# A change to a kernel

A Trainium2 kernel in raw Bass. Each change is traced through the code before it is run; then its result is given, and at the end why.

## The inputs

From the reference program:

~~~python
kernel_name = 'mk_recurrent_d2_jaxref_r8_3ecdf3'
~~~

The reference program's inputs, by name, type and shape:

~~~text
L0_attn_hidden_states: float32 [4, 512, 256]
L0_attn_in_proj_w: float32 [256, 8512]
L0_attn_conv_w: float32 [4352, 4]
L0_attn_conv_b: float32 [4352]
L0_attn_dt_bias: float32 [64]
L0_attn_A_log: float32 [64]
L0_attn_D_param: float32 [64]
L0_attn_norm_w: float32 [4096]
L0_attn_out_proj_w: float32 [4096, 256]
L0_ffn_w_gate_up: float32 [2048, 256]
L0_ffn_w_down: float32 [256, 1024]
L1_attn_Wqkv: float32 [256, 768]
L1_attn_bqkv: float32 [768]
L1_attn_Wo: float32 [256, 256]
L1_attn_bo: float32 [256]
L1_ffn_gate: float32 [256, 32]
L1_ffn_gate_up_proj: float32 [32, 256, 192]
L1_ffn_down_proj: float32 [32, 96, 256]
~~~

## The kernel

This version passes the check below. Parts that the changes do not touch are left out, as marked.

~~~python
import concourse.bass as bass
from concourse import mybir
from contextlib import ExitStack, contextmanager
F32 = mybir.dt.float32
F32R = mybir.dt.float32r
ALU = mybir.AluOpType
ACT = mybir.ActivationFunctionType
AX = mybir.AxisListType
P = 128
BATCH, SEQ, DM = 4, 512, 256
T = BATCH * SEQ
NT = T // P
KT = DM // P
CPB = SEQ // P
HEADS, HD, NS = 64, 64, 128
DI = HEADS * HD
PAIRS = HEADS // 2
DUOS = PAIRS // 2
UNITS = 2 * BATCH
EPS = 1e-5
MASKED = -3.0e38
@contextmanager
def phase_semaphores(nc, tag):
    taken = []
    def sem(name):
        taken.append(nc.alloc_semaphore(f"{tag}_{name}"))
        return taken[-1]
# ... lines 28 to 30 left out
def split_matmuls(pe, out, w_hi, w_lo, x_hi, x_lo, seeded=False, more=False):
    n = len(w_hi)
    part = seeded or more
# ... lines 34 to 36 left out
        last = pe.matmul(out, w_lo[k], x_hi[k], start=False, stop=(k == n - 1 and not more), skip_group_check=part)
    return last
def layernorm_phase(nc, tag, x_dram, ident, xt_hi, xt_lo, x=None):
    G = 4
    PAIRT = NT // 2
    with ExitStack() as ctx:
        sb = lambda n, s, d=F32: ctx.enter_context(nc.sbuf_tensor(f"{tag}_{n}", s, d))
        sem = ctx.enter_context(phase_semaphores(nc, tag))
# ... lines 45 to 54 left out
        pt = ctx.enter_context(nc.psum_tensor(f"{tag}_pt", [P, 4, KT, 2 * P], F32))
# ... lines 56 to 120 left out
def gated_ffn_phase(nc, tag, mt, wg_dram, wu_dram, wd_dram, xt_hi, xt_lo, gate_out, router=None, residual=None):
    with ExitStack() as ctx:
        sb = lambda n, s, d=F32: ctx.enter_context(nc.sbuf_tensor(f"{tag}_{n}", s, d))
        sem = ctx.enter_context(phase_semaphores(nc, tag))
        CH = 512
# ... lines 126 to 138 left out
        pg = ctx.enter_context(nc.psum_tensor(f"{tag}_pg", [P, 2, SEQ], F32))
# ... lines 140 to 146 left out
        h_ready = sem("h_ready") if router else up_used
        h_hi_done = sem("h_hi_done")
        h_lo_done = sem("h_lo_done")
# ... lines 150 to 156 left out
        for c in range(mt // TILES):
            cols = slice(c * CH, (c + 1) * CH)
# ... lines 159 to 252 left out
        def _(act):
            def split_high(n):
# ... lines 255 to 300 left out
        def _(dve):
            def split_low(n):
# ... lines 303 to 305 left out
            def scale(b):
# ... lines 307 to 309 left out
            def add(b):
# ... lines 311 to 313 left out
            def batch(b):
                for m in range(mt):
# ... lines 316 to 325 left out
                    dve.tensor_tensor(h_lo[:, m % 2, :], h[:, m % 2, :], h_hi[:, m % 2, :].bitcast(F32), ALU.subtract)\
                       .then_inc(h_lo_done, 1)
# ... lines 328 to 330 left out
                    elif residual:
                        if m == SCALE_AT:
                            scale(b - 1)
                        if m == ADD_AT:
                            add(b - 1)
            for n in range(PER):
                split_low(n)
            batch(0)
            with dve.Fori(1, BATCH) as b:
                batch(b)
            if residual:
# ... lines 342 to 348 stand in the diff
        W = 3 * P
        w_raw = sb("w_raw", [P, KT, W])
        w_hi = sb("w_hi", [P, KT, W], F32R)
        w_lo = sb("w_lo", [P, KT, W], F32R)
        cp = sb("cp", [P, 2, 5])
        dp = sb("dp", [P, 2])
        a_neg = sb("a_neg", [P, 1])
        y = sb("y", [P, 2, SEQ])
        b_t = sb("b_t", [P, T])
        v = sb("v", [P, T // 2])
        av = sb("av", [P, T // 2])
        u = sb("u", [P, T // 2])
        z = sb("z", [P, T // 2])
# ... lines 362 to 372 stand in the diff
        whi, wlo, proj = sem("whi"), sem("wlo"), sem("proj")
        conv0, taps, bc_ready, v_ready = sem("conv0"), sem("taps"), sem("bc_ready"), sem("v_ready")
        scal, vec = sem("scal"), sem("vec")
        keep_done, tr, ev, cbd, cbe = sem("keep_done"), sem("tr"), sem("ev"), sem("cbd"), sem("cbe")
        out_c, last_out, last_in, zeroed = sem("out_c"), sem("last_out"), sem("last_in"), sem("zeroed")
# ... lines 378 to 386 stand in the diff
            sp.dma_start(cp[:, :, :], conv_bc.rearrange("(s p) n -> p s n", p=P)).then_inc(prm_in, 16)
            for rows, _ in halves:
                sp.dma_start(dp[rows, :], dt_prm).then_inc(prm_in, 16)
            sp.wait_ge(scal, SC_LAST)
            for i, (rows, _) in enumerate(halves):
                sp.dma_start(last_d[:, i * NT // 2:(i + 1) * NT // 2], last[rows, :]).then_inc(last_out, 16)
# ... lines 393 to 407 stand in the diff
            pool.wait_ge(keep_done, 1)
            pool.memset(chunks(keep[:, :])[:, :, 0:1], 0.0).then_inc(keep_done, 1)
            pool.memset(out_acc[:, :, :], 0.0).then_inc(zeroed, 1)
            pool.memset(sq_acc[:, :, :], 0.0).then_inc(zeroed, 1)
        @block.tensor
        def _(pe):
            pe.wait_ge(wlo, 1)
            for b in range(BATCH):
                xs = slice(b * SEQ, (b + 1) * SEQ)
# ... lines 417 to 423 left out
            for b in range(BATCH):
# ... lines 425 to 427 left out
                for c in range(CPB):
                    t = slice((b * CPB + c) * P, (b * CPB + c + 1) * P)
                    m = pe.transpose(pt[b % 2][:, c * P:(c + 1) * P], b_t[:, t], ident[:, :])
                m.then_inc(cbd, 1)
                for c in range(CPB):
                    t = slice((b * CPB + c) * P, (b * CPB + c + 1) * P)
                    m = pe.matmul(pt[2 + b % 2][:, c * P:(c + 1) * P], b_t[:, t], c_t[:, t], start=True, stop=True)
# ... lines 435 to 445 stand in the diff
                    m.then_inc(tr, 1)
                    n += 1
        def field(f, q, i):
            src = pt[(2 * f + q) % 4][:, :].rearrange("p (c i k e) -> p c i k e", c=CPB, i=2, e=2)[:, :, i, :, :]
            return tab[:, :, q + 2 * i, f, :, :].rearrange("p k c e -> p c k e"), src
        @block.scalar
        def _(act):
            act.wait_ge(w_in, 16)
            act.activation(w_hi[:, :, :], w_raw[:, :, :], ACT.Copy).then_inc(whi, 1)
            act.wait_ge(prm_in, 48)
            act.activation(a_neg[:, :], dp[:, 1:2], ACT.Exp).then_inc(scal, 1)
            def conv_silu(b, s):
# ... lines 458 to 461 left out
            for b in range(BATCH):
# ... lines 463 to 469 left out
                rows = halves[b // 2][0]
                act.activation(v[rows, b % 2 * SEQ:(b % 2 + 1) * SEQ], pp[2][rows, :], ACT.Identity, bias=dp[rows, 0:1])\
                   .then_inc(v_ready, 1)
                conv_silu(b, 0)
                conv_silu(b, 1)
            act.wait_ge(v_ready, BATCH)
            act.activation(av[:, :], v[:, :], ACT.Abs).then_inc(scal, 1)
            act.wait_ge(scal, SC_ABS)
            act.activation(av[:, :], av[:, :], ACT.Exp, scale=-1.0).then_inc(scal, 1)
            act.wait_ge(vec, VEC_U)
            act.activation(z[:, :], u[:, :], ACT.Ln).then_inc(scal, 1)
# ... lines 481 to 492 stand in the diff
            dve.tensor_tensor(w_lo[:, :, :], w_raw[:, :, :], w_hi[:, :, :].bitcast(F32), ALU.subtract).then_inc(wlo, 1)
            dve.wait_ge(scal, SC_AEXP)
            dve.tensor_scalar(a_neg[:, :], a_neg[:, :], -1.0, None, ALU.mult).then_inc(vec, 1)
            for b in range(BATCH):
                for s in range(2):
                    n = 2 * b + s
                    dve.wait_ge(conv0, n + 1)
                    for j in range(1, 4):
                        if j > 1:
                            dve.wait_ge(taps, 3 * n + j - 1)
                        dve.scalar_tensor_tensor(y[:, s, j:SEQ], pp[s][:, 0:SEQ - j], cp[:, s, 3 - j:4 - j],
                                                 y[:, s, j:SEQ], ALU.mult, ALU.add).then_inc(taps, 1)
            def take_b(b):
                dve.wait_ge(cbd, 2 * b + 1)
                dve.tensor_copy(b_tok[:, b * CPB:(b + 1) * CPB, :],
                                pt[b % 2][:, :].rearrange("p (c n) -> p c n", n=NS)).then_inc(cbe, 1)
# ... lines 509 to 521 left out
            dve.wait_ge(vec, VEC_D)
            dve.tensor_scalar(cum[:, :], u[:, :], 0.0, None, ALU.is_equal).then_inc(vec, 1)
            dve.wait_ge(vec, VEC_Z)
            dve.tensor_tensor(z[:, :], z[:, :], cum[:, :], ALU.add).then_inc(vec, 1)
            dve.tensor_tensor(u[:, :], u[:, :], cum[:, :], ALU.add).then_inc(vec, 1)
            dve.wait_ge(vec, VEC_DEN)
            dve.reciprocal(u[:, :], u[:, :]).then_inc(vec, 1)
            dve.tensor_tensor(z[:, :], z[:, :], av[:, :], ALU.mult).then_inc(vec, 1)
            dve.wait_ge(vec, VEC_NUM2)
            dve.tensor_tensor(z[:, :], z[:, :], u[:, :], ALU.mult).then_inc(vec, 1)
            dve.wait_ge(vec, VEC_Q)
            dve.scalar_tensor_tensor(dt_t[:, :], v[:, :], 0.0, z[:, :], ALU.max, ALU.add).then_inc(vec, 1)
            dve.wait_ge(vec, VEC_DT)
            dve.tensor_scalar(v[:, :], dt_t[:, :], a_neg[:, :], None, ALU.mult).then_inc(vec, 1)
            dve.wait_ge(vec, VEC_DA)
# ... lines 537 to 554 stand in the diff
def pipeline(eng, *stages):
    def slots(k):
        for j in range(UNITS):
            for stage, lag in stages:
                q, s = divmod(j - lag, UNITS)
                duo = k + q
                if not isinstance(k, int) or 0 <= duo < DUOS:
                    stage(duo, s)
    slots(-1)
    slots(0)
    with eng.Fori(1, DUOS - 1) as k:
        slots(k)
    slots(DUOS - 1)
    slots(DUOS)
def even(stage):
    def even_units(k, j):
        if j % 2 == 0:
            stage(k, j)
    return even_units
def odd(stage):
    def odd_units(k, j):
        if j % 2 == 1:
# ... lines 577 to 583 stand in the diff
        pb = lambda n, w=SEQ: ctx.enter_context(nc.psum_tensor(f"ssm_{n}", [P, w], F32))
        R = 4
        L = UNITS
        w_raw = sb("w_raw", [P, 2, KT, 2 * P])
        w_hi = sb("w_hi", [P, 2, KT, 2 * P], F32R)
        w_lo = sb("w_lo", [P, 2, KT, 2 * P], F32R)
# ... lines 590 to 597 stand in the diff
        sg = sb("sg", [P, L, SEQ])
        xdt = sb("xdt", [P, R, SEQ])
        xw = sb("xw", [P, 2, SEQ - P])
        S = sb("S", [P, 2, CPB - 1, P])
        t1 = sb("t1", [P, 2, SEQ - P])
        t2 = sb("t2", [P, R, SEQ])
# ... lines 604 to 621 stand in the diff
        def turn(k, j):
            return k + 1
        @block.sync
        def _(sp):
            def weights(k, j):
                if j == 0:
                    wait(sp, w_ready, 2 * k)
                    sp.dma_start(w_raw[:, :, :, :].rearrange("p e k n -> p e (k n)"),
                                 w_dram[bass.ds(2 * k, 2)].rearrange("e p n -> p e n")).then_inc(w_in, 16)
            def out_weights(k, j):
                if j == 1:
                    wait(sp, wo_ready, k)
                    sp.dma_start(wo_raw[:, :, :], wo_dram[bass.ds(2 * k, 2)].rearrange("e p n -> p e n"))\
                      .then_inc(wo_in, 16)
            def tables(k, j):
                n, b, e = N(k, j), j // 2, j % 2
                pair = 2 * k + e
                wait(sp, rec_done, 2 * (n - L))
# ... lines 640 to 649 stand in the diff
                for i in range(2):
# ... lines 651 to 657 stand in the diff
                c = slice(s * P, (s + 1) * P)
                cols = slice(j // 2 * SEQ, (j // 2 + 1) * SEQ)
                if j < 2:
                    pe.wait_ge(w_ready, 2 * k + j + 1)
                wait(pe, used, at)
                split_matmuls(pe, bank[:, :], [w_hi[:, j % 2, i, c] for i in range(KT)],
                              [w_lo[:, j % 2, i, c] for i in range(KT)], [xt_hi[:, i, cols] for i in range(KT)],
                              [xt_lo[:, i, cols] for i in range(KT)]).then_inc(done, 1)
            def project_x(k, j):
# ... lines 667 to 672 stand in the diff
                wait(pe, xdt_ready, n - 1)
                for c in range(CPB):
                    last = pe.transpose(pt[:, c * P:(c + 1) * P], xs[:, j % R, c * P:(c + 1) * P], ident[:, :])
# ... lines 676 to 707 stand in the diff
                n, e = N(k, j), j % 2
                if j == 0:
                    pe.wait_ge(wo_ready, k + 1)
                pe.wait_ge(h_lo_done, n)
                if e == 0:
                    wait(pe, oacc_done, BATCH * k + j // 2)
                for c in range(CPB):
                    cs = slice(c * P, (c + 1) * P)
# ... lines 716 to 723 stand in the diff
                if j < 2:
                    act.wait_ge(w_in, 16 * (k + 1))
                    wait(act, g_ready, UNITS * k - 1 + j)
                    act.activation(w_hi[:, j, :, :], w_raw[:, j, :, :], ACT.Copy).then_inc(w_hi_done, 1)
            def conv_first(k, j):
                n = N(k, j)
                act.wait_ge(x_ready, n)
                act.wait_ge(prm_in[j], 16 * turn(k, j))
                wait(act, xs_ready, n - 2)
                act.activation(y[:, j % 2, :], px[:, :], ACT.Identity, bias=prm[:, j, 4:5], scale=prm[:, j, 3:4])\
                   .then_inc(conv0_done, 1)
            def gate(k, j):
                n = N(k, j)
                act.wait_ge(g_ready, n)
                wait(act, h_ready, n - L)
                act.activation(sg[:, j, :], pg[:, :], ACT.Silu).then_inc(gate_done, 1)
            def conv_silu(k, j):
                n = N(k, j)
                act.wait_ge(taps_done, 3 * n)
# ... lines 743 to 755 stand in the diff
                decay(k, j, 1)
            def first_state(k, j):
# ... lines 758 to 769 stand in the diff
                wait(act, out_done, n - 2)
                act.activation(h_hi[:, j % 2, :], h[:, j % R, :], ACT.Copy).then_inc(h_hi_done, 1)
            def squares(k, j):
                n = N(k, j)
# ... lines 774 to 782 stand in the diff
                if j < 2:
# ... lines 784 to 800 stand in the diff
                for i in range(1, 4):
                    if i > 1:
                        dve.wait_ge(taps_done, 3 * (n - 1) + i - 1)
                    dve.scalar_tensor_tensor(y[:, j % 2, i:SEQ], px[:, 0:SEQ - i], prm[:, j, 3 - i:4 - i],
                                             y[:, j % 2, i:SEQ], ALU.mult, ALU.add).then_inc(taps_done, 1)
            def x_times_dt(k, j):
                n = N(k, j)
                dve.wait_ge(tr_done, n)
                dve.wait_ge(tab_in[j], 16 * turn(k, j))
                wait(dve, yd_done, n - R)
# ... lines 811 to 825 stand in the diff
                wait(dve, h_lo_done, n - R)
                wait(dve, sq_done, n - R)
                dve.scalar_tensor_tensor(t2[:, j % R, :], xs[:, j % R, :], prm[:, j, 5:6], pyd[:, :], ALU.mult, ALU.add)\
                   .then_inc(t2_done, 1)
            def recurrence(k, j):
                n = N(k, j)
                dve.wait_ge(s1_done, n)
                for c in range(1, CPB - 1):
                    if c > 1:
                        dve.wait_ge(rec_done, 2 * (n - 1) + c - 1)
# ... lines 836 to 850 stand in the diff
                dve.wait_ge(out_done, N(k, j))
# ... lines 852 to 880 stand in the diff
            def h_low(k, j):
                n = N(k, j)
                pool.wait_ge(h_hi_done, n)
                wait(pool, out_done, n - 2)
                pool.tensor_tensor(h_lo[:, j % 2, :], h[:, j % R, :], h_hi[:, j % 2, :].bitcast(F32), ALU.subtract)\
                    .then_inc(h_lo_done, 1)
            def add_squares(k, j):
# ... lines 888 to 895 stand in the diff
        sem = ctx.enter_context(phase_semaphores(nc, "mo"))
        g = sb("g", [P, NT, DM])
        ones = sb("ones", [P, 1])
        var = sb("var", [P, NT])
        std = sb("std", [P, NT])
        rstd = sb("rstd", [P, NT])
        pv = ctx.enter_context(nc.psum_tensor("mo_pv", [P, NT], F32))
        ones_done, sums, var_done, std_done = map(sem, "ones_done sums var_done std_done".split())
        x_in, g_in = [sem(f"x_in{q}") for q in range(4)], [sem(f"g_in{q}") for q in range(4)]
        rstd_done, scaled, added, stored = map(sem, "rstd_done scaled added stored".split())
# ... lines 906 to 946 left out
def constants_phase(nc, ident, causal):
    with ExitStack() as ctx:
# ... lines 949 to 951 left out
        def _(pool):
# ... lines 953 to 955 left out
            pool.affine_select(out=ident[:, :], in_=ident[:, :], compare_op=ALU.not_equal, fill=1.0, base=0,
                               pattern=[[-1, P]], channel_multiplier=1).then_inc(ready, 1)
            pool.affine_select(out=causal[:, :], in_=causal[:, :], compare_op=ALU.is_ge, fill=0.0, base=0,
                               pattern=[[1, P]], channel_multiplier=-1).then_inc(ready, 1)
HN, HW = 16, 16
GROUP = 4
MASK_SCORE = 10000.0
def attention_constants_phase(nc, ident_b, block_b, head_mask, later, ones, count, floor):
    with ExitStack() as ctx:
        sem = ctx.enter_context(phase_semaphores(nc, "ac"))
# ... lines 966 to 969 left out
        def _(pool):
# ... lines 971 to 974 left out
            pool.affine_select(out=ident_b[:, :], in_=ident_b[:, :], compare_op=ALU.not_equal, fill=1.0, base=0,
                               pattern=[[-1, P]], channel_multiplier=1).then_inc(s1, 1)
            pool.affine_select(out=block_b[:, :], in_=block_b[:, :], compare_op=ALU.is_ge, fill=MASKED, base=0,
                               pattern=[[-1, P]], channel_multiplier=1).then_inc(s1, 1)
            pool.affine_select(out=later[:, :], in_=later[:, :], compare_op=ALU.is_ge, fill=0.0, base=-1,
                               pattern=[[-1, P]], channel_multiplier=1).then_inc(s1, 1)
            pool.affine_select(out=head_mask[:, :], in_=head_mask[:, :], compare_op=ALU.is_ge, fill=0.0, base=0,
                               pattern=[[-HW, P // HW]], channel_multiplier=1).then_inc(s1, 1)
            pool.wait_ge(s1, 10)
            pool.affine_select(out=head_mask[:, :], in_=head_mask[:, :], compare_op=ALU.is_ge, fill=0.0, base=HW - 1,
                               pattern=[[HW, P // HW]], channel_multiplier=-1).then_inc(s1, 1)
            pool.affine_select(out=floor[:, :], in_=floor[:, :], compare_op=ALU.is_ge, fill=-MASKED, base=SEQ - 2,
                               pattern=[[-P, CPB]], channel_multiplier=-1).then_inc(s1, 1)
# ... lines 988 to 992 left out
def attention_phase(nc, xt_hi, xt_lo, w_dram, b_dram, bv_dram, wo_dram, bo_dram, ident, s1_dram):
    with ExitStack() as ctx:
        sb = lambda n, s, d=F32: ctx.enter_context(nc.sbuf_tensor(f"at_{n}", s, d))
        sem = ctx.enter_context(phase_semaphores(nc, "at"))
# ... lines 997 to 999 left out
        later, ones = sb("later", [P, P]), sb("ones", [P, P])
# ... lines 1001 to 1004 left out
        UNITS = HN * CPB
        w_raw = sb("w_raw", [P, KT, W])
        w_hi, w_lo = sb("w_hi", [P, KT, W], F32R), sb("w_lo", [P, KT, W], F32R)
        bias = sb("bias", [P, 2 * KT])
# ... lines 1009 to 1011 left out
        split = sb("split", [P, 4 * KT, SEQ], F32R)
# ... lines 1013 to 1051 left out
        def _(sp):
# ... lines 1053 to 1057 left out
            def stack_head(b, h):
                if h >= 4:
                    sp.wait_ge(score_done, b * UNITS + (h - 3) * CPB)
                g, src = h // 8, slice(h % 8 * HW, (h % 8 + 1) * HW)
# ... lines 1062 to 1089 left out
        def _(pool):
            pool.memset(stack[:, :, :, :].bitcast(F32), 0.0).then_inc(cleared, 1)
            def mask_terms(b, g):
                n = b * GROUPS + g
                hs = slice(g * GROUP, (g + 1) * GROUP)
                cols = slice(g * GROUP * HW, (g + 1) * GROUP * HW)
# ... lines 1096 to 1109 left out
        def _(pe):
# ... lines 1111 to 1145 left out
            def batch(b, more):
                pe.wait_ge(vp_done, KT * b + KT)
                def scores(u):
                    h, i = divmod(u, CPB)
                    if i == 0:
                        pe.wait_ge(stacked[h % 4], 48 * (b * HN // 4 + h // 4 + 1))
                    if u >= 4:
                        pe.wait_ge(exp_done, b * UNITS + u - 3)
                    n = (i + 1) * P
                    out, t = sc[u % 4][:, 0:n], slice(i * P, (i + 1) * P)
                    pe.matmul(sc[u % 4][:, i * P:n], ident_b[:, :], block_b[:, :], start=True, stop=False,
                              skip_group_check=True)
                    pe.matmul(out, stack[:, h % 4, 0, t], stack[:, h % 4, 1, 0:n], start=False, stop=True,
                              skip_group_check=True).then_inc(score_done, 1)
# ... lines 1160 to 1224 left out
        def _(act):
# ... lines 1226 to 1228 left out
            def take(b, m):
                act.wait_ge(qk_done, b * 4 * KT + m + 1)
                wait(act, qk_lo_done, b * 2 * KT)
                act.activation(full[:, m, :], sc[m][:, :], ACT.Identity, bias=bias[:, m:m + 1],
                               scale=0.25 if m < KT else 1.0).then_inc(full_done, 1)
# ... lines 1234 to 1295 left out
        def _(dve):
# ... lines 1297 to 1320 left out
            def batch(b, more):
# ... lines 1322 to 1342 left out
                def combine(g):
                    n = b * GROUPS + g
                    hs = slice(g * GROUP, (g + 1) * GROUP)
                    cols = slice(g * GROUP * HW, (g + 1) * GROUP * HW)
# ... lines 1347 to 1387 left out
def router_phase(nc, xt_hi, xt_lo, wg_dram, ident, wt_dram):
    with ExitStack() as ctx:
        sb = lambda n, s, d=F32: ctx.enter_context(nc.sbuf_tensor(f"ro_{n}", s, d))
        sem = ctx.enter_context(phase_semaphores(nc, "ro"))
# ... lines 1392 to 1403 left out
        w_in, w_hi_done, w_lo_done, product, taken, logits, step, max_done, exp_done, keep_done, turned, wt_done, stored = map(
# ... lines 1405 to 1447 left out
        def _(dve):
# ... lines 1449 to 1473 left out
            then(dve.tensor_tensor_scan(flat(pre), flat(keep), flat(eq), 0.0, ALU.mult, ALU.add))
            then(dve.tensor_tensor(pre[:, :, :], pre[:, :, :], bc(need[:, :]), ALU.is_le))
            then(dve.tensor_tensor(eq[:, :, :], eq[:, :, :], pre[:, :, :], ALU.mult))
            then(dve.tensor_tensor(gt[:, :, :], gt[:, :, :], eq[:, :, :], ALU.add))
            then(dve.tensor_tensor(l[:, :, :], l[:, :, :], gt[:, :, :], ALU.mult))
            then(dve.reduce_sum(s[:, :], l[:, :, :], AX.X))
            then(dve.reciprocal(s[:, :], s[:, :]))
            then(dve.tensor_tensor(l[:, :, :], l[:, :, :], bc(s[:, :]), ALU.mult))
            assert n[0] == STEP_WT
# ... lines 1483 to 1490 stand in the diff
        ident, causal = sb(ctx, "ident", [P, P]), sb(ctx, "causal", [P, P])
        xt_hi, xt_lo = sb(ctx, "xt_hi", [P, KT, T], F32R), sb(ctx, "xt_lo", [P, KT, T], F32R)
        constants_phase(nc, ident, causal)
        layernorm_phase(nc, "ln0", x, ident, xt_hi, xt_lo)
        gated_ffn_phase(nc, "ffn", INTER // P, f0_gate, f0_up, f0_down, xt_hi, xt_lo, gate0)
        with ExitStack() as mamba:
            out_acc, sq_acc = sb(mamba, "out_acc", [P, NT, DM]), sb(mamba, "sq_acc", [P, BATCH, SEQ])
            with ExitStack() as ssm:
                b_tok, c_t, cb_m = sb(ssm, "b_tok", [P, NT, NS]), sb(ssm, "c_t", [P, T]), sb(ssm, "cb_m", [P, NT, P])
# ... lines 1500 to 1547 left out
~~~

## The check

Each version is built for the chip and then run in the instruction-level simulator with its race detector on. The run must end, and the outputs must be finite and agree with the reference within bounds. A version can fail by a data race, a semaphore race, a deadlock, NaN or inf, wrong values, a read of memory that it has not written, or a refusal by the build. The simulator fills memory that was never written with NaN and refuses most reads of bytes that still belong to an earlier tile. The race detector takes semaphore waits and drains, with what follows from them, as order. Queue order serves between TensorE's matmuls and transposes, except in the row-tile case below; on another engine it does not order a compute instruction's write after an earlier compute instruction's read, whatever the distance. It also counts as data races, when nothing orders them, two engines on one PSUM bank and 32-partition quadrant, reads included; two matmuls from different row tiles of one tiling mode into one bank and quadrant; and two Pool instructions in which different Q7 cores both read or both write the same 16 partitions, the cores being counted from each operand's start partition. A wait on an engine's compute instruction covers its earlier compute instructions. Most reads of SBUF or PSUM bytes last written under another tensor's name are refused, padding included.

## Change 1, to the kernel above

~~~diff
--- before.py
+++ after.py
@@ -342,7 +342,7 @@
                 scale(BATCH - 1)
                 add(BATCH - 1)
 def dynamics_phase(nc, xt_hi, xt_lo, w_bcdt, conv_bc, dt_prm, ident, causal, b_tok, c_t, cb_m, scratch, out_acc, sq_acc):
-    cum_d, ecum_d, last_d, tab_d = scratch
+    rows_d, ecum_d, last_d, tab_d = scratch
     with ExitStack() as ctx:
         sb = lambda n, s, d=F32: ctx.enter_context(nc.sbuf_tensor(f"dyn_{n}", s, d))
         sem = ctx.enter_context(phase_semaphores(nc, "dyn"))
@@ -362,11 +362,12 @@
         dt_t = sb("dt_t", [P, T // 2])
         keep = sb("keep", [P, T // 2])
         cum = sb("cum", [P, T // 2])
+        cum_hi, cum_lo = sb("cum_hi", [P, T // 2], F32R), sb("cum_lo", [P, T // 2], F32R)
         ecum = sb("ecum", [P, T // 2])
         wst = sb("wst", [P, T // 2])
         last = sb("last", [P, NT // 2])
         last_b = sb("last_b", [P, HEADS, NT])
-        tab = sb("tab", [P, PAIRS, BATCH, 4, CPB, 2])
+        tab = sb("tab", [P, PAIRS, BATCH, 3, CPB, 2])
         pp = [ctx.enter_context(nc.psum_tensor(f"dyn_pp{i}", [P, SEQ], F32)) for i in range(3)]
         pt = [ctx.enter_context(nc.psum_tensor(f"dyn_pt{i}", [P, SEQ], F32)) for i in range(4)]
         w_in, prm_in = sem("w_in"), sem("prm_in")
@@ -378,9 +379,9 @@
         block = ctx.enter_context(nc.Block())
         halves = [(slice(i * HEADS, (i + 1) * HEADS), slice(i * T // 2, (i + 1) * T // 2)) for i in range(2)]
         chunks = lambda ap: ap.rearrange("p (c t) -> p c t", t=P)
-        SC_AEXP, SC_ABS, SC_EXP, SC_LN, SC_LAST, SC_ECUM, SC_WST = range(1, 8)
+        SC_AEXP, SC_ABS, SC_EXP, SC_LN, SC_LAST, SC_ECUM, SC_CUMHI, SC_WST = range(1, 9)
         (VEC_ANEG, VEC_U, VEC_D, VEC_Z, VEC_NUM, VEC_DEN, VEC_REC, VEC_NUM2, VEC_Q, VEC_DT, VEC_DA,
-         VEC_CUM, VEC_DIFF) = range(1, 14)
+         VEC_CUM, VEC_CUMLO, VEC_DIFF) = range(1, 15)
         @block.sync
         def _(sp):
             sp.dma_start(w_raw[:, :, :], w_bcdt.rearrange("(k p) n -> p k n", p=P)).then_inc(w_in, 16)
@@ -393,15 +394,18 @@
             sp.wait_ge(last_out, 32)
             sp.dma_start(last_b[:, :, :].rearrange("p h c -> p (h c)"),
                          last_d.rearrange("(a h) c -> a (h c)", a=1).broadcast_to([P, HEADS * NT])).then_inc(last_in, 16)
-            sp.wait_ge(vec, VEC_CUM)
-            for rows, cols in halves:
-                sp.dma_start(cum_d[:, cols], cum[rows, :]).then_inc(out_c, 16)
+            sp.wait_ge(scal, SC_CUMHI)
+            sp.wait_ge(vec, VEC_CUMLO)
+            for i, (rows, cols) in enumerate(halves):
+                for part, src in enumerate((cum_hi, cum_lo)):
+                    sp.dma_start(rows_d[:, 2 * i:2 * i + 2, part, :], src[rows, :].bitcast(F32).rearrange("p (b t) -> p b t", b=2))\
+                      .then_inc(out_c, 16)
             sp.wait_ge(scal, SC_ECUM)
             for rows, cols in halves:
                 sp.dma_start(ecum_d[:, cols], ecum[rows, :]).then_inc(out_c, 16)
-            sp.wait_ge(ev, 4 * BATCH)
+            sp.wait_ge(ev, 3 * BATCH)
             sp.dma_start(tab_d, tab[:, :, :, :, :, :].rearrange("p k b f c e -> p (k b f c e)")).then_inc(out_c, 16)
-            sp.wait_ge(out_c, 80)
+            sp.wait_ge(out_c, 112)
         @block.gpsimd
         def _(pool):
             pool.memset(keep[:, :], 1.0).then_inc(keep_done, 1)
@@ -435,11 +439,9 @@
                 m.then_inc(cbd, 1)
             n = 0
             pe.wait_ge(cbe, 2 * BATCH)
-            for f, (src, sm, at) in enumerate(((cum, vec, VEC_CUM), (dt_t, vec, VEC_DT), (wst, scal, SC_WST))):
+            for f, (src, sm, at) in enumerate(((dt_t, vec, VEC_DT), (wst, scal, SC_WST))):
                 pe.wait_ge(sm, at)
                 for q in range(BATCH // 2):
-                    if n >= 4:
-                        pe.wait_ge(ev, 2 * (n - 3))
                     for c in range(CPB):
                         t = slice((q * CPB + c) * P, (q * CPB + c + 1) * P)
                         m = pe.transpose(pt[n % 4][:, c * P:(c + 1) * P], src[:, t], ident[:, :])
@@ -481,12 +483,9 @@
             act.wait_ge(vec, VEC_CUM)
             act.activation(last[:, :], chunks(cum[:, :])[:, :, P - 1], ACT.Exp).then_inc(scal, 1)
             act.activation(ecum[:, :], cum[:, :], ACT.Exp).then_inc(scal, 1)
+            act.activation(cum_hi[:, :], cum[:, :], ACT.Copy).then_inc(scal, 1)
             act.wait_ge(vec, VEC_DIFF)
             act.activation(wst[:, :], wst[:, :], ACT.Exp).then_inc(scal, 1)
-            for q in range(BATCH // 2):
-                act.wait_ge(tr, q + 1)
-                for i in range(2):
-                    act.activation(*field(0, q, i), ACT.Copy, scale=-1.0).then_inc(ev, 1)
         @block.vector
         def _(dve):
             dve.wait_ge(whi, 1)
@@ -537,18 +536,19 @@
             dve.wait_ge(keep_done, 2)
             dve.tensor_tensor_scan(cum[:, :], keep[:, :], v[:, :], 0.0, ALU.mult, ALU.add).then_inc(vec, 1)
             dve.wait_ge(vec, VEC_CUM)
+            dve.wait_ge(scal, SC_CUMHI)
+            dve.tensor_tensor(cum_lo[:, :], cum[:, :], cum_hi[:, :].bitcast(F32), ALU.subtract).then_inc(vec, 1)
             cc = chunks(cum[:, :])
             dve.tensor_tensor(chunks(wst[:, :]), cc[:, :, P - 1:P].broadcast_to([P, NT // 2, P]), cc,
                               ALU.subtract).then_inc(vec, 1)
-            for n in range(2, 6):
+            for n in range(4):
                 dve.wait_ge(tr, n + 1)
-                dve.wait_ge(ev, 2 * n)
                 for i in range(2):
                     dve.tensor_copy(*field(n // 2, n % 2, i)).then_inc(ev, 1)
             dve.wait_ge(last_in, 16)
             for b in range(BATCH):
                 src = last_b[:, :, b * CPB:(b + 1) * CPB].rearrange("p (k e) c -> p c k e", e=2)
-                dve.tensor_copy(tab[:, :, b, 3, :, :].rearrange("p k c e -> p c k e"), src).then_inc(ev, 1)
+                dve.tensor_copy(tab[:, :, b, 2, :, :].rearrange("p k c e -> p c k e"), src).then_inc(ev, 1)
 def wait(eng, sem, count):
     if not isinstance(count, int) or count > 0:
         eng.wait_ge(sem, count)
@@ -577,7 +577,7 @@
             stage(k, j)
     return odd_units
 def ssm_phase(nc, xt_hi, xt_lo, w_dram, wo_dram, prm_dram, ident, b_tok, c_t, cb_m, scratch, out_acc, sq_acc):
-    cum_d, ecum_d, last_d, tab_d = scratch
+    rows_d, ecum_d, last_d, tab_d = scratch
     with ExitStack() as ctx:
         sb = lambda n, s, d=F32: ctx.enter_context(nc.sbuf_tensor(f"ssm_{n}", s, d))
         sem = ctx.enter_context(phase_semaphores(nc, "ssm"))
@@ -590,8 +590,11 @@
         wo_raw = sb("wo_raw", [P, 2, DM + 1])
         wo_hi, wo_lo = sb("wo_hi", [P, 2, DM], F32R), sb("wo_lo", [P, 2, DM], F32R)
         prm = sb("prm", [P, L, 6])
-        tab = sb("tab", [P, L, 4, CPB * 2])
-        cm = sb("cm", [P, L, 2, SEQ])
+        tab = sb("tab", [P, L, 3, CPB * 2])
+        own = sb("own", [P, 2, 2, P], F32R)
+        other = sb("other", [P, 2, 2, SEQ], F32R)
+        flags = sb("flags", [P, CPB, P])
+        m_t = sb("m_t", [P, R, 2, SEQ])
         er = sb("er", [P, R, SEQ - P])
         y = sb("y", [P, 2, SEQ])
         xs = sb("xs", [P, R, SEQ])
@@ -604,18 +607,19 @@
         h = t2
         h_hi, h_lo = sb("h_hi", [P, 2, SEQ], F32R), sb("h_lo", [P, 2, SEQ], F32R)
         sq = sb("sq", [P, 2, SEQ])
-        px, pg, pt, pyd, pst, pyo = (pb(n) for n in ("px", "pg", "pt", "pyd", "pst", "pyo"))
+        px, pg, pt, pyd, ps, pd = (pb(n) for n in ("px", "pg", "pt", "pyd", "ps", "pd"))
         po = pb("po", CPB * DM)
         names = ("w_in wo_in w_hi_done w_ready wo_ready x_ready g_ready conv0_done taps_done gate_done xs_ready "
-                 "tr_done xdt_ready xw_ready masked exp_done m_ready yd_done st_done s1_done rec_done yo_done "
-                 "t2_done t1_done hs_done h_ready sq_done acc_done out_done oacc_done mask_begun "
-                 "wo_scaled wo_hi_done h_hi_done h_lo_done")
+                 "tr_done xdt_ready xw_ready d_ready exp_done m_ready yd_done st_done s1_done rec_done yo_done "
+                 "t2_done t1_done hs_done h_ready sq_done acc_done out_done oacc_done "
+                 "flags_done rows_set wo_hi_done h_hi_done h_lo_done")
         (w_in, wo_in, w_hi_done, w_ready, wo_ready, x_ready, g_ready, conv0_done, taps_done, gate_done, xs_ready,
-         tr_done, xdt_ready, xw_ready, masked, exp_done, m_ready, yd_done, st_done, s1_done, rec_done, yo_done,
-         t2_done, t1_done, hs_done, h_ready, sq_done, acc_done, out_done, oacc_done, mask_begun,
-         wo_scaled, wo_hi_done, h_hi_done, h_lo_done) = map(sem, names.split())
-        prm_in, tab_in, cm_in = ([sem(f"{n}{b}") for b in range(L)] for n in ("prm_in", "tab_in", "cm_in"))
+         tr_done, xdt_ready, xw_ready, d_ready, exp_done, m_ready, yd_done, st_done, s1_done, rec_done, yo_done,
+         t2_done, t1_done, hs_done, h_ready, sq_done, acc_done, out_done, oacc_done,
+         flags_done, rows_set, wo_hi_done, h_hi_done, h_lo_done) = map(sem, names.split())
+        prm_in, tab_in = ([sem(f"{n}{b}") for b in range(L)] for n in ("prm_in", "tab_in"))
         er_in = [sem(f"er_in{b}") for b in range(R)]
+        own_in, other_in = ([sem(f"{n}{b}") for b in range(2)] for n in ("own_in", "other_in"))
         block = ctx.enter_context(nc.Block())
         def N(k, j):
             return UNITS * k + j + 1
@@ -640,10 +644,15 @@
                 wait(sp, t2_done, n - L)
                 sp.dma_start(prm[:, j, :], prm_dram[bass.ds(pair, 1)].rearrange("a p n -> (a p) n")).then_inc(prm_in[j], 16)
                 sp.dma_start(tab[:, j].rearrange("p f n -> p (f n)"),
-                             tab_d[:, bass.ds((pair * BATCH + b) * 32, 32)]).then_inc(tab_in[j], 16)
-                wait(sp, yd_done, n - L)
-                sp.dma_start(cm[:, j, :, :], cum_d[bass.ds(2 * pair, 2), b * SEQ:(b + 1) * SEQ].unsqueeze(0)
-                             .broadcast_to([P, 2, SEQ])).then_inc(cm_in[j], 16)
+                             tab_d[:, bass.ds((pair * BATCH + b) * 24, 24)]).then_inc(tab_in[j], 16)
+            def cum_rows(k, j):
+                r, b, pair = j % 2, j // 2, 2 * k + j % 2
+                if isinstance(k, int) and k == 0 and j < 2:
+                    sp.wait_ge(rows_set, 6)
+                wait(sp, d_ready, 2 * (N(k, j) - 2))
+                heads = rows_d[bass.ds(2 * pair, 2), b, :, :]
+                sp.dma_start(other[0:2, r, :, :].bitcast(F32), heads.rearrange("e s t -> s e t")).then_inc(other_in[r], 16)
+                sp.dma_start(own[2:2 + 2 * CPB, r, :, :].bitcast(F32), heads.rearrange("e s (c t) -> (s c) e t", t=P)).then_inc(own_in[r], 16)
             def exp_cum(k, j):
                 r, b, pair = j % R, j // 2, 2 * k + j % 2
                 wait(sp, t1_done, N(k, j) - R)
@@ -651,7 +660,7 @@
                     sp.dma_start(er[i * HD:(i + 1) * HD, r, :],
                                  ecum_d[bass.ds(2 * pair + i, 1), b * SEQ + P:(b + 1) * SEQ].broadcast_to([HD, SEQ - P]))\
                       .then_inc(er_in[r], 16)
-            pipeline(sp, (weights, -6), (out_weights, 0), (tables, 0), (exp_cum, 2))
+            pipeline(sp, (weights, -6), (out_weights, 0), (tables, 0), (cum_rows, 2), (exp_cum, 2))
         @block.tensor
         def _(pe):
             def project(k, j, s, bank, done, used, at):
@@ -667,6 +676,16 @@
                 project(k, j, 0, px, x_ready, taps_done, 3 * (N(k, j) - 1))
             def project_gate(k, j):
                 project(k, j, 1, pg, g_ready, gate_done, N(k, j) - 1)
+            def decay_difference(k, j, e):
+                n, r = N(k, j), j % 2
+                pe.wait_ge(own_in[r], 16 * (4 * k + j // 2 + 1))
+                pe.wait_ge(other_in[r], 16 * (4 * k + j // 2 + 1))
+                wait(pe, m_ready, 2 * (n - 1) + e)
+                pe.matmul(pd[:, :], own[:, r, e, :], other[:, r, e, :], start=True, stop=True).then_inc(d_ready, 1)
+            def difference_first(k, j):
+                decay_difference(k, j, 0)
+            def difference_second(k, j):
+                decay_difference(k, j, 1)
             def transposes(k, j):
                 n = N(k, j)
                 pe.wait_ge(xs_ready, n)
@@ -676,32 +695,30 @@
                 last.then_inc(tr_done, 1)
             def y_diag(k, j):
                 n = N(k, j)
-                pe.wait_ge(m_ready, n)
+                pe.wait_ge(m_ready, 2 * n)
                 pe.wait_ge(xdt_ready, n)
                 wait(pe, t2_done, n - 1)
                 for c in range(CPB):
                     for e in range(2):
                         t = slice(c * P, (c + 1) * P)
                         last = pe.matmul(pyd[e * HD:(e + 1) * HD, t], xdt[:, j % R, c * P + e * HD:c * P + (e + 1) * HD],
-                                         cm[:, j, e, t], start=True, stop=True)
+                                         m_t[:, j % R, e, t], start=True, stop=True)
                 last.then_inc(yd_done, 1)
             def states(k, j):
                 n = N(k, j)
                 pe.wait_ge(xw_ready, n)
-                wait(pe, rec_done, 2 * (n - 1))
-                wait(pe, s1_done, n - 1)
+                wait(pe, t1_done, n - 1)
                 for c in range(CPB - 1):
                     t = slice(c * P, (c + 1) * P)
-                    last = pe.matmul(pst[:, t], b_tok[:, j // 2 * CPB + c, :], xw[:, j % 2, t], start=True, stop=True)
+                    last = pe.matmul(ps[:, t], b_tok[:, j // 2 * CPB + c, :], xw[:, j % 2, t], start=True, stop=True)
                 last.then_inc(st_done, 1)
             def y_off(k, j):
                 n = N(k, j)
                 pe.wait_ge(rec_done, 2 * n)
                 pe.wait_ge(s1_done, n)
-                wait(pe, t1_done, n - 1)
                 for c in range(1, CPB):
                     t = (j // 2 * CPB + c) * P
-                    last = pe.matmul(pyo[:, (c - 1) * P:c * P], S[:, j % 2, c - 1, :], c_t[:, t:t + P],
+                    last = pe.matmul(ps[:, (c - 1) * P:c * P], S[:, j % 2, c - 1, :], c_t[:, t:t + P],
                                      start=True, stop=True)
                 last.then_inc(yo_done, 1)
             def project_out(k, j):
@@ -716,8 +733,8 @@
                     last = split_matmuls(pe, po[:, c * DM:(c + 1) * DM], [h_hi[:, j % 2, cs]], [h_lo[:, j % 2, cs]],
                                          [wo_hi[:, e, :]], [wo_lo[:, e, :]], seeded=(e == 1 or c % 2 == 1), more=(e == 0))
                 last.then_inc(out_done, 1)
-            pipeline(pe, (project_x, 0), (odd(project_gate), 0), (y_off, 4), (states, 3), (transposes, 2), (y_diag, 3),
-                     (project_out, 6), (even(project_gate), 0))
+            pipeline(pe, (project_x, 0), (difference_first, 2), (y_off, 4), (project_gate, 0), (states, 3), (transposes, 2),
+                     (difference_second, 2), (project_out, 6), (y_diag, 3))
         @block.scalar
         def _(act):
             def split_high(k, j):
@@ -743,13 +760,8 @@
                 wait(act, t2_done, n - R)
                 act.activation(xs[:, j % R, :], y[:, j % 2, :], ACT.Silu).then_inc(xs_ready, 1)
             def decay(k, j, e):
-                act.wait_ge(masked, N(k, j))
-                act.wait_ge(tab_in[j], 16 * turn(k, j))
-                for c in range(CPB):
-                    t = slice(c * P, (c + 1) * P)
-                    last = act.activation(cm[:, j, e, t], cm[:, j, e, t], ACT.Exp,
-                                          bias=tab[:, j, 0, 2 * c + e:2 * c + e + 1])
-                last.then_inc(exp_done, 1)
+                act.wait_ge(d_ready, 2 * N(k, j) - 1 + e)
+                act.activation(pd[:, :], pd[:, :], ACT.Exp).then_inc(exp_done, 1)
             def decay_first(k, j):
                 decay(k, j, 0)
             def decay_second(k, j):
@@ -758,12 +770,14 @@
                 n = N(k, j)
                 act.wait_ge(st_done, n)
                 wait(act, yo_done, n - 2)
-                act.activation(S[:, j % 2, 0, :], pst[:, 0:P], ACT.Copy).then_inc(s1_done, 1)
+                act.activation(S[:, j % 2, 0, :], ps[:, 0:P], ACT.Copy).then_inc(s1_done, 1)
             def out_weights_high(k, j):
                 if j == 6:
-                    act.wait_ge(wo_scaled, 2 * (k + 1))
+                    act.wait_ge(wo_in, 16 * (k + 1))
                     wait(act, out_done, UNITS * k)
-                    act.activation(wo_hi[:, :, :], wo_raw[:, :, 0:DM], ACT.Copy).then_inc(wo_hi_done, 1)
+                    for e in range(2):
+                        act.activation(wo_hi[:, e, :], wo_raw[:, e, 0:DM], ACT.Copy, scale=wo_raw[:, e, DM:DM + 1])\
+                           .then_inc(wo_hi_done, 1)
             def h_high(k, j):
                 n = N(k, j)
                 act.wait_ge(h_ready, n)
@@ -774,9 +788,8 @@
                 act.wait_ge(h_ready, n)
                 wait(act, acc_done, n - 2)
                 act.activation(sq[:, j % 2, :], h[:, j % R, :], ACT.Square).then_inc(sq_done, 1)
-            pipeline(act, (split_high, -1), (out_weights_high, 0), (even(conv_first), 0), (h_high, 5), (decay_first, 1),
-                     (first_state, 3), (decay_second, 1), (squares, 5), (odd(conv_silu), 1), (even(gate), 0),
-                     (odd(conv_first), -1), (even(conv_silu), 0), (odd(gate), -1))
+            pipeline(act, (decay_first, 2), (split_high, -1), (out_weights_high, 0), (conv_first, 0), (squares, 6),
+                     (h_high, 5), (first_state, 3), (decay_second, 2), (gate, 0), (conv_silu, 1))
         @block.vector
         def _(dve):
             def split_low(k, j):
@@ -784,17 +797,13 @@
                     dve.wait_ge(w_hi_done, 2 * k + j + 1)
                     dve.tensor_tensor(w_lo[:, j, :, :], w_raw[:, j, :, :], w_hi[:, j, :, :].bitcast(F32), ALU.subtract)\
                        .then_inc(w_ready, 1)
-            def scale_out_weights(k, j):
-                if j == 4:
-                    dve.wait_ge(wo_in, 16 * (k + 1))
-                    for e in range(2):
-                        dve.tensor_scalar(wo_raw[:, e, 0:DM], wo_raw[:, e, 0:DM], wo_raw[:, e, DM:DM + 1], None, ALU.mult)\
-                           .then_inc(wo_scaled, 1)
             def out_weights_low(k, j):
                 if j == 6:
-                    dve.wait_ge(wo_hi_done, k + 1)
-                    dve.tensor_tensor(wo_lo[:, :, :], wo_raw[:, :, 0:DM], wo_hi[:, :, :].bitcast(F32), ALU.subtract)\
-                       .then_inc(wo_ready, 1)
+                    for e in range(2):
+                        dve.wait_ge(wo_hi_done, 2 * k + e + 1)
+                        last = dve.scalar_tensor_tensor(wo_lo[:, e, :], wo_raw[:, e, 0:DM], wo_raw[:, e, DM:DM + 1],
+                                                        wo_hi[:, e, :].bitcast(F32), ALU.mult, ALU.subtract)
+                    last.then_inc(wo_ready, 1)
             def conv_taps(k, j):
                 n = N(k, j)
                 dve.wait_ge(conv0_done, n)
@@ -811,15 +820,19 @@
                 wait(dve, xw_ready, n - R)
                 dve.tensor_tensor(xdt[:, j % R, :].rearrange("p (n d) -> p n d", d=HD),
                                   pt[:, :].rearrange("p (n d) -> p n d", d=HD),
-                                  tab[:, j, 1, :].unsqueeze(2).broadcast_to([P, 2 * CPB, HD]), ALU.mult)\
+                                  tab[:, j, 0, :].unsqueeze(2).broadcast_to([P, 2 * CPB, HD]), ALU.mult)\
                    .then_inc(xdt_ready, 1)
-            def scores(k, j):
+            def scores(k, j, e):
                 c = j // 2 * CPB
-                for e in range(2):
-                    dve.wait_ge(exp_done, 2 * N(k, j) - 1 + e)
-                    last = dve.tensor_tensor(cm[:, j, e, :], cm[:, j, e, :],
-                                             cb_m[:, c:c + CPB, :].rearrange("p c i -> p (c i)"), ALU.mult)
-                last.then_inc(m_ready, 1)
+                dve.wait_ge(exp_done, 2 * N(k, j) - 1 + e)
+                wait(dve, yd_done, N(k, j) - R)
+                dve.scalar_tensor_tensor(m_t[:, j % R, e, :], pd[:, :], 1.0,
+                                         cb_m[:, c:c + CPB, :].rearrange("p c i -> p (c i)"), ALU.min, ALU.mult)\
+                   .then_inc(m_ready, 1)
+            def scores_first(k, j):
+                scores(k, j, 0)
+            def scores_second(k, j):
+                scores(k, j, 1)
             def direct_term(k, j):
                 n = N(k, j)
                 dve.wait_ge(yd_done, n)
@@ -836,15 +849,15 @@
                     for e in range(2):
                         d = slice(e * HD, (e + 1) * HD)
                         last = dve.scalar_tensor_tensor(S[:, j % 2, c, d], S[:, j % 2, c - 1, d],
-                                                        tab[:, j, 3, 2 * c + e:2 * c + e + 1],
-                                                        pst[:, c * P + e * HD:c * P + (e + 1) * HD], ALU.mult, ALU.add)
+                                                        tab[:, j, 2, 2 * c + e:2 * c + e + 1],
+                                                        ps[:, c * P + e * HD:c * P + (e + 1) * HD], ALU.mult, ALU.add)
                     last.then_inc(rec_done, 1)
             def off_term(k, j):
                 n = N(k, j)
                 dve.wait_ge(yo_done, n)
                 dve.wait_ge(er_in[j % R], 32 * (2 * k + j // R + 1))
                 wait(dve, hs_done, n - 2)
-                dve.tensor_tensor(t1[:, j % 2, :], pyo[:, 0:SEQ - P], er[:, j % R, :], ALU.mult).then_inc(t1_done, 1)
+                dve.tensor_tensor(t1[:, j % 2, :], ps[:, 0:SEQ - P], er[:, j % R, :], ALU.mult).then_inc(t1_done, 1)
             def add_out(k, j):
                 if j % 2 == 0:
                     return
@@ -852,29 +865,32 @@
                 b = j // 2
                 acc = out_acc[:, b * CPB:(b + 1) * CPB, :].rearrange("p c d -> p (c d)")
                 dve.tensor_tensor(acc, po[:, :], acc, ALU.add).then_inc(oacc_done, 1)
-            pipeline(dve, (direct_term, 4), (scores, 2), (split_low, -1), (out_weights_low, 0), (off_term, 4),
-                     (conv_taps, 0), (x_times_dt, 2), (recurrence, 3), (add_out, 6), (scale_out_weights, 0))
+            dve.memset(own[:, :, :, :].bitcast(F32), 0.0).then_inc(rows_set, 1)
+            dve.wait_ge(rows_set, 1)
+            dve.memset(own[0:2, :, :, :].bitcast(F32), 1.0).then_inc(rows_set, 1)
+            dve.wait_ge(flags_done, 3)
+            for r in range(2):
+                for e in range(2):
+                    dve.tensor_copy(other[:, r, e, :], flags[:, :, :].rearrange("p c t -> p (c t)")).then_inc(rows_set, 1)
+            pipeline(dve, (off_term, 4), (scores_first, 2), (split_low, -1), (out_weights_low, 0), (conv_taps, 0),
+                     (recurrence, 3), (scores_second, 2), (add_out, 6), (x_times_dt, 2), (direct_term, 3))
         @block.gpsimd
         def _(pool):
-            def mask(k, j):
-                pool.wait_ge(cm_in[j], 16 * turn(k, j))
-                pool.sem_inc(mask_begun, 1)
-                m = cm[:, j, :, :].rearrange("p e (c i) -> p (e c) i", i=P)
-                pool.affine_select(out=m, in_=m, compare_op=ALU.is_ge, fill=masked_value, base=0,
-                                   pattern=[[0, 2 * CPB], [1, P]], channel_multiplier=-1).then_inc(masked, 1)
             def x_to_state(k, j):
                 n = N(k, j)
                 pool.wait_ge(xdt_ready, n)
                 wait(pool, st_done, n - 2)
                 pool.tensor_tensor(xw[:, j % 2, :].rearrange("p (n d) -> p n d", d=HD),
                                    xdt[:, j % R, 0:SEQ - P].rearrange("p (n d) -> p n d", d=HD),
-                                   tab[:, j, 2, 0:2 * (CPB - 1)].unsqueeze(2).broadcast_to([P, 2 * (CPB - 1), HD]),
+                                   tab[:, j, 1, 0:2 * (CPB - 1)].unsqueeze(2).broadcast_to([P, 2 * (CPB - 1), HD]),
                                    ALU.mult).then_inc(xw_ready, 1)
-            def gated(k, j):
+            def add_terms(k, j):
                 n = N(k, j)
                 pool.wait_ge(t1_done, n)
                 pool.wait_ge(t2_done, n)
                 pool.tensor_tensor(t2[:, j % R, P:SEQ], t2[:, j % R, P:SEQ], t1[:, j % 2, :], ALU.add).then_inc(hs_done, 1)
+            def gated(k, j):
+                n = N(k, j)
                 pool.wait_ge(hs_done, n)
                 pool.wait_ge(gate_done, n)
                 pool.tensor_tensor(h[:, j % R, :], t2[:, j % R, :], sg[:, j, :], ALU.mult).then_inc(h_ready, 1)
@@ -888,8 +904,13 @@
                 pool.wait_ge(sq_done, N(k, j))
                 wait(pool, acc_done, N(k, j) - 1)
                 pool.tensor_tensor(sq_acc[:, j // 2, :], sq_acc[:, j // 2, :], sq[:, j % 2, :], ALU.add).then_inc(acc_done, 1)
-            masked_value = pool.to_reg(MASKED)
-            pipeline(pool, (mask, 0), (h_low, 5), (gated, 4), (x_to_state, 2), (add_squares, 5))
+            pool.memset(flags[:, :, :], 0.0).then_inc(flags_done, 1)
+            for part in range(2):
+                pool.wait_ge(flags_done, part + 1)
+                pool.affine_select(out=flags[:, :, :], in_=flags[:, :, :], compare_op=ALU.not_equal, fill=-1.0,
+                                   base=-2 - part * CPB, pattern=[[-1, CPB], [0, P]], channel_multiplier=1)\
+                    .then_inc(flags_done, 1)
+            pipeline(pool, (gated, 5), (add_squares, 7), (x_to_state, 3), (add_terms, 4), (h_low, 5))
 def mamba_output_phase(nc, x_dram, gate_dram, out_acc, sq_acc, x, x1_dram):
     with ExitStack() as ctx:
         sb = lambda n, s, d=F32: ctx.enter_context(nc.sbuf_tensor(f"mo_{n}", s, d))
@@ -1483,8 +1504,8 @@
 def recurrent_layers(nc, x, w_xg, w_bcdt, conv_bc, dt_prm, prm, w_out, f0_gate, f0_up, f0_down,
                      w_qkv, b_qk, b_v, w_o, b_o, w_router, f1_gate, f1_up, f1_down, out):
     dram = lambda n, s: nc.dram_tensor(n, s, F32).ap()
-    scratch = (dram("cum", [HEADS, T]), dram("ecum", [HEADS, T]), dram("last", [HEADS, NT]),
-               dram("tables", [P, PAIRS * BATCH * 4 * CPB * 2]))
+    scratch = (dram("cum_rows", [HEADS, BATCH, 2, SEQ]), dram("ecum", [HEADS, T]), dram("last", [HEADS, NT]),
+               dram("tables", [P, PAIRS * BATCH * 3 * CPB * 2]))
     gate0, s1, x1, w_tok = dram("gate0", [T, DM]), dram("s1", [T, DM]), dram("x1", [T, DM]), dram("w_tok", [EXPERTS, T])
     with ExitStack() as ctx:
         sb = lambda c, n, s, d=F32: c.enter_context(nc.sbuf_tensor(n, s, d))
~~~

### Trace

1. Hunks in order.
- Dynamics: `cum_d` becomes `rows_d`; new SBUF `cum_hi`, `cum_lo`; `tab` goes from 4 fields to 3.
- `SC_*` and `VEC_*` renumbered.
- SP: four row DMAs, `ev` limit `3 * BATCH`, `out_c` limit 112.
- PE: field 0 transposes and the `ev` wait dropped. ACT: `cum_hi` added, field copies dropped. DVE: `cum_lo` added, four evictions instead of two halves.
- SSM buffers: `cm` out; `own`, `other`, `flags`, `m_t` in. Banks `pst`, `pyo` become `ps`; new `pd`.
- Semaphores: `masked`, `cm_in`, `mask_begun`, `wo_scaled` out; `d_ready`, `flags_done`, `rows_set`, `own_in`, `other_in` in.
- SP `cum_rows`; PE `decay_difference`; ACT exp on `pd`; DVE `scores` with min; out weights scaled on ACT and DVE; pool `gated` split in two; the PE, ACT, DVE and pool pipelines reordered.
- DRAM: `cum_rows` and a smaller `tables`.

2. Dynamics counters. ACT increments `scal`: a_neg 1, abs 2, exp 3, ln 4, last 5, ecum 6, `cum_hi` 7, then wst 8 after `VEC_DIFF`. This matches `range(1, 9)`. DVE: scan 12, `cum_lo` 13, diff 14. DVE waits `SC_CUMHI`, which needs only `VEC_CUM` (12), so no cycle. `out_c`: 4 + 2 + 1 = 7 DMAs, 112. `ev`: 4 × 2 + 4 = 12 = `3 * BATCH`. Counts agree.

3. Does removing `pe.wait_ge(ev, ...)` expose a PSUM bank? Now n runs 0..3 on `pt[0..3]`, each once; earlier use of those banks is covered by `pe.wait_ge(cbe, 2 * BATCH)`. DVE reads bank n after `tr` n+1. `field(n // 2, n % 2, i)` reads `pt[n]`. Destination fields are 0 (dt), 1 (wst), 2 (last), which are the indices the SSM reads. Closed.

4. Row layout. `rows_d[:, 2i:2i+2, part, :]` is [64, 2, 512] and the source [64, 1024] splits to the same shape. Each half holds batches 2i, 2i+1. The table stride is 3·4·2 = 24, as in `* 24, 24`. Dynamics growth is 8 KiB less 4 KiB; listed buffers of that phase come to about 81 KiB, and the outer ones to about 81 KiB, under 208. The SSM shrinks: 32 KiB of `cm` against 2 + 8 + 2 + 16.

5. PSUM space: six one-bank tensors plus `po` at 4·256·4 = 4096 bytes, two banks: eight in all. It fits.

6. The matmul's meaning. `own` rows 0,1 are 1.0, rows 2..9 hold hi then lo by chunk ("(s c)"), the rest 0. `other` rows 0,1 hold hi and lo of all 512 positions; rows 2..9 come from `flags`. The select fills -1.0 where p - c - 2 - 4·part = 0, so p = 2+c or 6+c. Product: cum_i - cum_s within chunk c. The sign and layout are right, and hi/lo keep fp32 accuracy. Rows 10..127 are 0 on both sides, both written, so no NaN enters.

7. Who writes those bytes before PE reads? DVE: memset (1), wait 1, memset of rows 0:2 (2), four copies (6), after `flags_done` 3 from one memset and two selects. SP waits `rows_set` 6 at k = 0, j < 2, before the first DMA on either r. PE waits both DMA semaphores and so inherits that order. The lag 2 stage first fires in `slots(0)` with an integer k = 0, so the condition is met. Closed.

8. Reuse of slot r. Unit n's DMA waits `d_ready` 2(n-2), both matmuls of n-2 done. PE waits 16(4k + j//2 + 1): j=0 16, j=6 64, k=1 j=0 80. At most one DMA per semaphore is in flight. The 8-partition AP merges s (step 512) and c (step 128, count 4) cleanly; partitions come from dim 0 only. The row DMAs into the F32R tiles go through `.bitcast(F32)` with already rounded values, and so do the memsets of `own` with 0.0 and 1.0.

9. Bank `pd` between PE, ACT, DVE. Matmul e waits `m_ready` 2(n-1)+e; unit 1: 0, 1; unit 2: 2, 3. ACT waits `d_ready` 2n-1+e, DVE waits `exp_done` 2n-1+e, then increments `m_ready`. Strict rotation, one engine on the bank at a time, as the Trainium skill's PSUM page demands. `m_t` ring: `yd_done` N-4. Closed.

10. Bank `ps`. states(n) waits `t1_done` n-1; `first_state` reads after `st_done`; recurrence waits `s1_done`; y_off waits `rec_done` 2n and `s1_done`; `off_term` waits `yo_done`. PE issues y_off(t-4) before states(t-3), so states' wait on t1 of t-4 can be met by DVE's first stage. Closed.

11. Deadlock inside slot t. diff1(t-2) needs scores of t-3 (slot t-1). diff2(t-2) needs `scores_first(t-2)`: DVE has only `off_term(t-4)` before it, and its y_off is earlier on PE. ACT has `decay_first` first. states(t-3) needs `x_to_state(t-3)`: pool has gated(t-5), whose adds were slot t-1, and add_squares(t-7), whose square was slot t-1. recurrence(t-3) needs states and first_state; ahead of the latter ACT has h_high(t-5), fed by gated(t-5). add_out(t-6) needs project_out(t-6), fed by h_low(t-6) in slot t-1. direct_term(t-3) needs y_diag(t-3), whose m_ready 2n came in slot t-1, and squares(t-7) in slot t-1. No cycle found in a middle slot; edges drop stages whole.

12. Weights. split_high(t+1) waits `g_ready` 8k-1+j: j=0 covers unit index 8k-2, the last even user; project_x of it precedes on PE. Out weights: slot 8k+6, ACT waits `out_done` 8k (project_out of index 8k-1 was slot 8k+5); DVE waits 2k+1 then 2k+2; `wo_ready` is on the last and covers the earlier. project_out j=0 at the same slot is later on PE than what these need. `wo_raw` reload waits `wo_ready` k, which includes ACT's reads.

13. Tables reload waits `rec_done` 2(n-8) and `t2_done` n-8. The pool read of field 1 precedes states, hence rec_done. ACT no longer reads `tab`. `gated` reads `t2[0:P]` through hs_done, which followed t2_done. `sg` is guarded by h_ready n-8. Closed.

14. Does masking after exp bring infinity? At the masked positions the difference is positive, up to the decay sum over 127 steps, and exp may overflow. DVE then does `ALU.min` with 1.0 before `ALU.mult`, giving 1 × `cb_m`. At the kept positions exp ≤ 1. With causal zeros in `cb_m`, the product is 0. The lines building `cb_m` are left out, as are the input magnitudes. An inf would exist only inside `pd`; whether the check objects to it there is not settled by the printed lines. The output stays finite.

15. Operands: `scale=wo_raw[:, e, DM:DM+1]` is a [P,1] pointer, which ScalarE takes. `scores` has one PSUM tensor input. Pool touches SBUF only. The in-place exp in PSUM is fp32.

16. Weighing: counts, ring reuse and bank handovers all close. The riskiest new access is PE's second matmul into `pd` while DVE reads it, closed by `wait(pe, m_ready, 2 * (n - 1) + e)`. The residual doubt is the overflow in `pd`, neutralised by `ALU.min`. A pass is expected.

Verdict before the run: it passes the check (chance of passing: 78 in 100).

### Result

The version produced NaN or inf.

~~~text
NonfiniteError: dt.float32@ssm_pd_set:[[512, 128], [1, 512]]_acted has 8832 nonfinite elements, 13.4765625%
~~~

## Trying a fix

Step 14 found it: `ssm_pd` is `pd`, written by ACT's in-place `ACT.Exp`, and 8832 of its 128 × 512 elements are nonfinite, 13.4765625%. `ALU.min` follows the write. The repair tried caps the difference at 0 between matmul and exponential, on DVE, in `scores`.

~~~diff
--- before.py
+++ after.py
@@ -613,9 +613,9 @@
                  "tr_done xdt_ready xw_ready d_ready exp_done m_ready yd_done st_done s1_done rec_done yo_done "
                  "t2_done t1_done hs_done h_ready sq_done acc_done out_done oacc_done "
-                 "flags_done rows_set wo_hi_done h_hi_done h_lo_done")
+                 "flags_done rows_set wo_hi_done h_hi_done h_lo_done clamped")
         (w_in, wo_in, w_hi_done, w_ready, wo_ready, x_ready, g_ready, conv0_done, taps_done, gate_done, xs_ready,
          tr_done, xdt_ready, xw_ready, d_ready, exp_done, m_ready, yd_done, st_done, s1_done, rec_done, yo_done,
          t2_done, t1_done, hs_done, h_ready, sq_done, acc_done, out_done, oacc_done,
-         flags_done, rows_set, wo_hi_done, h_hi_done, h_lo_done) = map(sem, names.split())
+         flags_done, rows_set, wo_hi_done, h_hi_done, h_lo_done, clamped) = map(sem, names.split())
         prm_in, tab_in = ([sem(f"{n}{b}") for b in range(L)] for n in ("prm_in", "tab_in"))
         er_in = [sem(f"er_in{b}") for b in range(R)]
@@ -761,5 +761,5 @@
                 act.activation(xs[:, j % R, :], y[:, j % 2, :], ACT.Silu).then_inc(xs_ready, 1)
             def decay(k, j, e):
-                act.wait_ge(d_ready, 2 * N(k, j) - 1 + e)
+                act.wait_ge(clamped, 2 * N(k, j) - 1 + e)
                 act.activation(pd[:, :], pd[:, :], ACT.Exp).then_inc(exp_done, 1)
             def decay_first(k, j):
@@ -825,4 +825,6 @@
             def scores(k, j, e):
                 c = j // 2 * CPB
+                dve.wait_ge(d_ready, 2 * N(k, j) - 1 + e)
+                dve.tensor_scalar(pd[:, :], pd[:, :], 0.0, None, ALU.min).then_inc(clamped, 1)
                 dve.wait_ge(exp_done, 2 * N(k, j) - 1 + e)
                 wait(dve, yd_done, N(k, j) - R)
~~~

The exponential now reads values of at most 0, and causal entries keep their values apart from rounding at the diagonal. The bank passes PE, DVE, ACT, DVE, PE; `clamped` counts as `d_ready` does. The new wait adds no cycle: each difference matmul precedes on PE whatever DVE issues later. One semaphore is added and no buffer. The remaining risk is a second fault in the reordered pipelines or the row DMAs, hidden until now. Chance of passing: 80 in 100.

The patched version passed the check.

The run confirms that capping at 0 before `ACT.Exp` removes the fault, not only the report, and shows no second one; it was not run on a chip. Each half gains a DVE pass and a handover, and `ALU.min` with 1.0 in `scores` is left nearly idle. The forecast's "each difference matmul precedes on PE whatever DVE issues later" is false: `transposes` precedes `difference_second`, yet DVE issues `x_times_dt` after `scores_second`. No cycle follows.

## Why change 1 failed

The deciding rule is the check's: it lists NaN or inf as a failure, and here it was applied to a PSUM tensor that is not an output. Before the change, `pool.affine_select(... fill=masked_value ...)` replaced the positions with t < s ahead of the exponential, and change 1 removed it.

On a chip the min would probably turn inf into 1.0 and `cb_m` would remove it. The lines building `cb_m` are left out, so harm is unclear (not run).

The trace in hindsight. Step 14 reached the exact place and let it go: "An inf would exist only inside `pd`; whether the check objects to it there is not settled by the printed lines." The check lists "NaN or inf" among the failures without limiting it to outputs.

The step also left the size of the sum open. `dt_t` is built as max(v, 0) plus a log term, a softplus-like form. At v = 0 that form gives about 0.693, and over 127 steps with decay rate 1 about 88.0, just under the fp32 exp limit of about 88.7. Nothing printed bounds the sum below that. The removed `affine_select` ahead of `ACT.Exp` was a strong sign that those positions needed care.

Step 16 then called the overflow "neutralised by `ALU.min`", though that min reads what the Exp has already written. The patched version puts a min ahead of it.

Step 1 misdescribes the DVE change as "four evictions instead of two halves": DVE evicted four banks before as well (`range(2, 6)`), and what went away is ACT's two. This has no bearing on the failure. The counts in steps 2, 4, 7 and 8 hold on recount.

To carry over. When a change moves a mask or clamp from before an exp to after it, bound the exp's input over the whole tile, masked positions included, because this check refuses an intermediate inf even if the next instruction would clamp it.
